# A change to a kernel

A Trainium2 kernel in Tile for eight cores. Each change is traced through the code before it is run; then its result is given, and at the end why.

## The inputs

From the reference program:

~~~python
kernel_name = 'mk_hybrid_d1_jaxref_r8_95f911'
~~~

The reference program's inputs, by name, type and shape, before any split over the cores:

~~~text
L0_attn_a_x: bfloat16 [2, 1024, 128]
L0_attn_a_W_kv_down: bfloat16 [128, 128]
L0_attn_a_W_k_up: bfloat16 [128, 128]
L0_attn_a_W_v_up: bfloat16 [128, 128]
L0_attn_a_W_q: bfloat16 [128, 128]
L0_attn_a_W_q_rope: bfloat16 [128, 32]
L0_attn_a_W_k_rope: bfloat16 [128, 32]
L0_attn_a_W_o: bfloat16 [128, 128]
L0_attn_b_qkv_weights: bfloat16 [128, 384]
L0_ffn_router_w: bfloat16 [8, 128]
L0_ffn_w1: bfloat16 [8, 128, 512]
L0_ffn_b1: bfloat16 [8, 512]
L0_ffn_w2: bfloat16 [8, 512, 128]
L0_ffn_b2: bfloat16 [8, 128]
~~~

## The kernel

This version passes the check below.

~~~python
import numpy as np
import ml_dtypes
from concourse import mybir
import concourse.bass as bass
BF = mybir.dt.bfloat16
F32 = mybir.dt.float32
AF = mybir.ActivationFunctionType
ALU = mybir.AluOpType
AX = mybir.AxisListType
EPS = 1e-5
CAP = 257
GROUPS = [list(range(8))]
def input_shard_spec():
    return {"L0_attn_a_x": ("core_a", None, None)}
def _bf(a):
    return np.ascontiguousarray(np.asarray(a, dtype=np.float32).astype(ml_dtypes.bfloat16))
def _constants():
    p = np.arange(128)
    ident = np.eye(128)
    s2 = np.zeros((128, 128))
    for a in range(2):
        for b in range(2):
            for r in range(32):
                s2[64 + 32 * a + r, 64 + 32 * b + r] = 1
    m127 = np.eye(128)
    m127[127, :] = -1
    m127[:, 127] = 0
    blk = (p[:, None] // 64 == p[None, :] // 64) * 1.0
    hma = np.where(p[:, None] < 64, (p[:, None] // 8 == np.arange(8)[None, :]), 1.0)
    hmb = (p[:, None] % 16 == np.arange(16)[None, :]) * 1.0
    cst = np.concatenate([ident, s2, m127, blk, hma, hmb], axis=1)
    inv = 1.0 / 10000.0 ** (np.arange(0, 32, 2, dtype=np.float32) / 32)
    inv = inv.astype(np.float32)
    f = np.concatenate([inv, inv])
    def table(t, head):
        ang = (t.astype(np.float32)[None, :] * f[:, None]).astype(np.float32)
        return np.concatenate([np.full((64, len(t)), head), np.cos(ang), np.sin(ang)], axis=0)
    kt = table(np.arange(1024), 1.0)
    m = np.arange(256)
    per_core = []
    for c in range(4):
        t = 128 * (m // 32) + 32 * c + m % 32
        mask = (p[:, None] <= 32 * c + np.arange(32)[None, :]) * 1.0
        pick = (p[:, None] < 16) * (p[:, None] % 8 == 2 * c + p[None, :] // 64) * 1.0
        own = (p[:, None] == 32 * c + np.arange(32)[None, :]) * 1.0
        per_core.append(np.concatenate([table(t, 0.0), mask, pick, own], axis=1))
    j = p % 64
    q = 1.0 / 64
    cf = np.stack([j * q, j * q**2 - q, -q + 0 * j, j * q**3 - q**2, -q**2 + 0 * j,
                   (p < 64) * q**3, (p >= 64) * q**3, (p == 0) * 1.0, (p == 64) * 1.0,
                   np.full(128, EPS), np.full(128, -0.5)] + [np.full(128, -0.5)] * 5, axis=1)
    return _bf(cst), _bf(kt), _bf(np.stack(per_core)), np.ascontiguousarray(cf.astype(np.float32))
def kernel(tc, ins, outs):
    nc = tc.nc
    x = ins["L0_attn_a_x"]
    out = outs[0]
    cst_np, kt_np, pc_np, cf_np = _constants()
    cst_d = nc.inline_tensor(cst_np, name="cst")
    kt_d = nc.inline_tensor(kt_np, name="ktab")
    pc_d = nc.inline_tensor(pc_np, name="percore")
    cf_d = nc.inline_tensor(cf_np, name="cf")
    pid = nc.partition_id()
    c = pid % 4
    r0 = (pid // 4) * 4
    with tc.sbuf_pool(name="sb", bufs=1) as sb, \
            tc.sbuf_pool(name="wk", bufs=2) as wk, \
            tc.psum_pool(name="big", bufs=2) as big, \
            tc.psum_pool(name="hp", bufs=2) as hp, \
            tc.psum_pool(name="sm", bufs=2) as sm, \
            tc.manual_schedule():
        def t(shape, dt, name):
            return sb.tile(shape, dt, name=name)
        def w(shape, dt, name, bufs=2):
            return wk.tile(shape, dt, name=name, bufs=bufs)
        def ps(shape, dt=F32):
            return sm.tile(shape, dt, name="ps")
        def ph(shape, dt=F32):
            return hp.tile(shape, dt, name="ph")
        def psbig(shape):
            return big.tile(shape, F32, name="pb")
        V, A, P, PE = nc.vector, nc.scalar, nc.gpsimd, nc.tensor
        xb = t([128, 8, 128], BF, "xb")
        xv = x[0].rearrange("(a p) d -> p a d", p=128)
        cst = t([128, 536], BF, "cst_s")
        wd = t([128, 128], BF, "wd")
        fr = t([128, 320], BF, "fr")
        wq = t([128, 160], BF, "wq")
        kt = t([128, 1024], BF, "kt")
        pc = t([128, 448], BF, "pc")
        cf = t([128, 16], F32, "cf")
        nc.sync.dma_start(out=xb[:, 0:4, :], in_=xv[:, 0:4, :])
        A.dma_start(out=wd[:], in_=ins["L0_attn_a_W_kv_down"][:, :])
        A.dma_start(out=cst[:], in_=cst_d[:, :])
        P.dma_start(out=wq[:, 0:128], in_=ins["L0_attn_a_W_q"][:, :])
        P.dma_start(out=wq[:, 128:160], in_=ins["L0_attn_a_W_q_rope"][:, :])
        A.dma_start(out=fr[:, 0:128], in_=ins["L0_attn_a_W_k_up"][:, :])
        A.dma_start(out=fr[:, 128:160], in_=ins["L0_attn_a_W_k_rope"][:, :])
        A.dma_start(out=fr[:, 192:320], in_=ins["L0_attn_a_W_v_up"][:, :])
        nc.sync.dma_start(out=pc[:], in_=pc_d[bass.ds(c, 1), :, :].rearrange("o p f -> p (o f)"))
        nc.sync.dma_start(out=xb[:, 4:8, :], in_=xv[:, 4:8, :])
        nc.sync.dma_start(out=kt[:, 0:512], in_=kt_d[:, 0:512])
        nc.sync.dma_start(out=kt[:, 512:1024], in_=kt_d[:, 512:1024])
        nc.sync.dma_start(out=cf[:], in_=cf_d[:, :])
        wo = t([128, 128], BF, "wo")
        nc.sync.dma_start(out=wo[:], in_=ins["L0_attn_a_W_o"][:, :])
        rw = t([8, 128], BF, "rw")
        nc.sync.dma_start(out=rw[:], in_=ins["L0_ffn_router_w"][:, :])
        w1 = t([128, 8, 512], BF, "w1")
        w1b = t([127, 8, 512], BF, "w1b")
        w1d = ins["L0_ffn_w1"]
        nc.sync.dma_start(out=w1[0:127, :, :], in_=w1d[:, 0:127, :].rearrange("e d h -> d e h"))
        nc.sync.dma_start(out=w1[127:128, :, :], in_=ins["L0_ffn_b1"][:, :].unsqueeze(0))
        nc.sync.dma_start(out=w1b[:], in_=w1d[:, 127:128, :].rearrange("e o h -> o e h").broadcast_to([127, 8, 512]))
        wqkv = t([128, 384], BF, "wqkv")
        nc.sync.dma_start(out=wqkv[:], in_=ins["L0_attn_b_qkv_weights"][:, :])
        w2 = t([128, 8, 4, 128], BF, "w2")
        nc.sync.dma_start(out=w2[:], in_=ins["L0_ffn_w2"][:, :, :].rearrange("e (k p) d -> p e k d", k=4))
        b2 = t([1, 8, 128], BF, "b2")
        nc.sync.dma_start(out=b2[:], in_=ins["L0_ffn_b2"][:, :].unsqueeze(0))
        ident, s2, m127, blk = (cst[:, 128 * i:128 * i + 128] for i in range(4))
        hmas, hmbs = cst[:, 512:520], cst[:, 520:536]
        mask, pick, own = pc[:, 256:288], pc[0:16, 288:416], pc[:, 416:448]
        wqa = t([128, 2, 128], BF, "wqa")
        wqr = t([128, 128], BF, "wqr")
        P.memset(wqa[:], 0.0)
        P.memset(wqr[:], 0.0)
        va = t([128, 8, 16, 9], BF, "va")
        P.memset(va[:, :, :, 8:9], 1.0)
        hma = t([128, 8, 128], BF, "hma")
        hmb = t([128, 16, 128], BF, "hmb")
        ones = t([128, 128], BF, "ones")
        onesf = t([128, 128], F32, "onesf")
        pt = [t([128, 4, 16, 128], BF, "pt0"), t([128, 8, 16, 128], BF, "pt1")]
        zf = [t([128, 128], BF, f"zf{i}") for i in range(2)]
        nh = t([128, 4], F32, "nh")
        V.memset(nh[:], -0.5)
        epst = t([128, 1], F32, "epst")
        V.memset(epst[:], EPS)
        dum = t([128, 1], F32, "dum")
        def rstd(mv, n, name):
            ve = w([128, n], F32, "ve" + name)
            V.tensor_scalar_add(ve[:], mv[:, :, 1], EPS)
            r = w([128, n], F32, "rs" + name)
            P.tensor_tensor(r[:], ve[:], nh[:, 0:n], ALU.pow)
            return r
        def stats(srcs, name):
            n = len(srcs)
            st = w([128, n, 6], F32, "st" + name)
            mv = w([128, n, 2], F32, "mv" + name)
            for a, s in enumerate(srcs):
                V.bn_stats(st[:, a, :], s)
            for a in range(n):
                V.bn_aggr(mv[:, a, :], st[:, a, :])
            return mv
        tp = ps([128, 128], BF)
        PE.transpose(tp[:], wd[:], ident)
        wdT = t([128, 128], BF, "wdT")
        A.copy(wdT[:], tp[:])
        P.tensor_copy(wqr[:, 64:96], wq[:, 128:160])
        P.tensor_copy(wqr[:, 112:128], wq[:, 128:144])
        P.tensor_copy(wqa[:, :, 0:64], wq[:, 0:128].rearrange("p (g f) -> p g f", g=2))
        P.tensor_copy(hma[:], hmas.unsqueeze(2).broadcast_to([128, 8, 128]))
        V.tensor_scalar_mul(wqr[:, 96:112], wq[:, 144:160], -1.0)
        A.activation(out=dum[:], in_=epst[:], func=AF.Sqrt)
        mv0 = stats([xb[:, a, :] for a in range(4)], "x")
        sd = w([128, 4], F32, "sd")
        A.activation(out=sd[:], in_=mv0[:, :, 1], func=AF.Sqrt, bias=epst[:])
        r0_ = w([128, 4], F32, "r0_")
        V.reciprocal(r0_[:], sd[:])
        A.activation(out=dum[:], in_=sd[:, 0:1], func=AF.Exp)
        P.tensor_scalar_mul(fr[:, 160:176], fr[:, 144:160], -1.0)
        P.tensor_copy(fr[:, 176:192], fr[:, 128:144])
        fp = ps([128, 320])
        PE.matmul(fp[:], lhsT=wdT[:], rhs=fr[:], start=True, stop=True)
        wka = t([128, 2, 128], BF, "wka")
        wva = t([128, 128], BF, "wva")
        A.copy(wka[:, :, 0:64], fp[:, 0:128].rearrange("p (g f) -> p g f", g=2))
        A.copy(wka[:, :, 64:128], fp[:, 128:192].unsqueeze(1).broadcast_to([128, 2, 64]))
        A.copy(wva[:], fp[:, 192:320])
        ztA = t([128, 1024], BF, "ztA")
        ka = t([128, 2, 1024], BF, "ka")
        zo = t([128, 2, 128], BF, "zo")
        qa = [t([128, 2, 8, 128], BF, f"qa{i}") for i in range(2)]
        zz = [t([128, 4, 128], BF, f"zz{q}") for q in range(2)]
        def z_norm(q, mv, r, a, eng):
            eng.tensor_scalar(zz[q][:, a, :], xb[:, 4 * q + a, :], mv[:, a, 0:1], r[:, a:a + 1], ALU.subtract, ALU.mult)
        def own_z(hf, eng_copy):
            tz = ph([128, 128])
            for i in range(4):
                PE.matmul(tz[:, 32 * i:32 * i + 32], lhsT=zz[hf][:, i, :], rhs=own, start=(i == 0), stop=(i == 3), skip_group_check=True)
            eng_copy(zo[:, hf, :], tz[:])
        def q_proj(hf):
            qp = ps([128, 128])
            PE.matmul(qp[:], lhsT=wqr[:], rhs=zo[:, hf, :], start=True, stop=True)
            pr = w([128, 128], BF, "pr")
            V.tensor_mul(pr[:], qp[:], pc[:, 128 * hf:128 * hf + 128])
            return pr
        def q_sum(hf, pr, eng_copy):
            qp2 = ps([128, 2, 128])
            for g in range(2):
                PE.matmul(qp2[:, g, :], lhsT=wqa[:, g, :], rhs=zo[:, hf, :], start=(g == 0), stop=False, skip_group_check=True)
            for g in range(2):
                PE.matmul(qp2[:, g, :], lhsT=s2, rhs=pr[:], start=False, stop=True, skip_group_check=True)
            qb = w([128, 2, 128], BF, "qb")
            eng_copy(qb[:], qp2[:])
            return qb
        def q_expand(hf, qb, g):
            V.tensor_mul(qa[hf][:, g], qb[:, g].unsqueeze(1).broadcast_to([128, 8, 128]), hma[:])
        def z_trans(q, eng_copy):
            tz = ps([128, 4, 128], BF)
            for a in range(4):
                PE.transpose(tz[:, a, :], zz[q][:, a, :], ident)
            eng_copy(ztA[:, 512 * q:512 * q + 512], tz[:].rearrange("p a f -> p (a f)"))
        def k_proj(q, g):
            kp = ph([128, 512])
            PE.matmul(kp[:], lhsT=wka[:, g, :], rhs=ztA[:, 512 * q:512 * q + 512], start=True, stop=True)
            V.tensor_mul(ka[:, g, 512 * q:512 * q + 512], kp[:], kt[:, 512 * q:512 * q + 512])
        def v_proj(q, eng_copy):
            vp = ph([128, 4, 128])
            for a in range(4):
                J = 4 * q + a
                PE.matmul(vp[:, a, :], lhsT=ztA[:, 128 * J:128 * J + 128], rhs=wva[:], start=True, stop=True)
            eng_copy(va[:, 4 * q:4 * q + 4, :, 0:8], vp[:].rearrange("p a (h f) -> p a h f", h=16))
        def drain(*gens):
            live = list(gens)
            while live:
                live = [g for g in live if next(g, StopIteration) is not StopIteration]
        for a in range(4):
            z_norm(0, mv0, r0_, a, V)
        own_z(0, V.tensor_copy)
        z_trans(0, A.copy)
        pr = q_proj(0)
        k_proj(0, 0)
        qb = q_sum(0, pr, A.copy)
        k_proj(0, 1)
        q_expand(0, qb, 0)
        q_expand(0, qb, 1)
        mv1 = stats([xb[:, 4 + a, :] for a in range(4)], "x")
        v_proj(0, A.copy)
        def pool_fills():
            for J, n in ((1, 32), (2, 64), (3, 96)):
                P.memset(pt[0][:, J, :, 0:n], 0.0)
            P.memset(ones[:], 1.0)
            P.memset(onesf[:], 1.0)
            for J, n in ((1, 32), (2, 64), (3, 96)):
                P.memset(pt[1][:, J + 4, :, 0:n], 0.0)
            for i in range(2):
                P.memset(zf[i][:, 127:128], 1.0)
        pool_fills()
        wqb = t([128, 128], BF, "wqb")
        wkb = t([128, 8, 2, 32], BF, "wkb")
        def pool_late():
            P.tensor_copy(hmb[:], hmbs.unsqueeze(2).broadcast_to([128, 16, 128]))
            P.tensor_copy(wqb[:].rearrange("d (b h) -> d b h", b=8), wqkv[:, 0:128].rearrange("d (h b) -> d b h", b=8))
            P.memset(wkb[:], 0.0)
            for par in range(2):
                P.tensor_copy(wkb[:, :, par, 16 * par:16 * par + 16], wqkv[:, 128:256].rearrange("d (h j) -> d j h", j=8))
        class Attn:
            def __init__(self, k_lhsT, q_rhs, scale, pre=None):
                self.k, self.q, self.scale, self.pre = k_lhsT, q_rhs, scale, pre
                self.units = []
                for hf in range(2):
                    b = 4 * hf
                    tri = [("p", b, 0), ("p", b, 2), ("p", b + 1, 2), ("s", b + 1, b + 3), ("p", b + 2, 2)]
                    full = [("p", J, il) for J in range(b) for il in (0, 2)]
                    done = [[], [b], [], [b + 1], [b + 2, b + 3]] + [[J] if il else [] for _, J, il in full]
                    for u, d in zip(tri + full, done):
                        self.units.append((hf, u, d))
                self.acc = [None, None]
                self.n = [0, 0]
            def front(self, idx):
                hf, (kind, J, o), _ = self.units[idx]
                P_ = pt[hf]
                if kind == "p":
                    s = psbig([128, 16, 64])
                    for g in range(2):
                        PE.matmul(s[:, 8 * g:8 * g + 8, :], lhsT=self.k(g, J), rhs=self.q(hf, g, 32 * o, 64), start=True, stop=True)
                    A.activation(out=P_[:, J, :, 32 * o:32 * o + 64], in_=s[:], func=AF.Exp, scale=self.scale)
                else:
                    s = psbig([128, 2, 16, 32])
                    for u, JJ in enumerate((J, o)):
                        il = JJ - 4 * hf
                        for g in range(2):
                            PE.matmul(s[:, u, 8 * g:8 * g + 8, :], lhsT=self.k(g, JJ), rhs=self.q(hf, g, 32 * il, 32), start=True, stop=True)
                    for u, JJ in enumerate((J, o)):
                        il = JJ - 4 * hf
                        A.activation(out=P_[:, JJ, :, 32 * il:32 * il + 32], in_=s[:, u], func=AF.Exp, scale=self.scale)
            def domask(self, idx):
                hf, (kind, J, o), _ = self.units[idx]
                for JJ, il in ([(J, o)] if kind == "p" else [(J, J - 4 * hf), (o, o - 4 * hf)]):
                    if JJ == 4 * hf + il:
                        sl = pt[hf][:, JJ, :, 32 * il:32 * il + 32]
                        V.tensor_mul(sl, sl, mask.unsqueeze(1).broadcast_to([128, 16, 32]))
            def back(self, idx):
                hf, _, dn = self.units[idx]
                nJ = 4 if hf == 0 else 8
                for J in dn:
                    if self.acc[hf] is None:
                        self.acc[hf] = ph([128, 16, 9])
                    acc = self.acc[hf]
                    first = self.n[hf] == 0
                    self.n[hf] += 1
                    for h in range(16):
                        PE.matmul(acc[:, h, :], lhsT=pt[hf][:, J, h, :], rhs=va[:, J, h, :], start=(first and h == 0), stop=(self.n[hf] == nJ), skip_group_check=True)
                return self.n[hf] == nJ and dn
            def run(self, sides, post):
                N = len(self.units)
                for idx in range(N):
                    self.front(idx)
                    sides[:] = [g for g in sides if next(g, StopIteration) is not StopIteration]
                    if idx:
                        self.domask(idx - 1)
                        if self.back(idx - 1):
                            sides.append(post(0))
                drain(*sides)
        rT = t([128, 8], BF, "rT")
        xr = [t([128, 128], F32, f"xr{i}") for i in range(2)]
        def router_weights():
            tpr = ps([128, 8], BF)
            PE.transpose(tpr[:], rw[:], ident[0:8, 0:8])
            rT0 = t([128, 8], BF, "rT0")
            V.tensor_copy(rT0[:], tpr[:])
            yield
            rp2 = ps([128, 8])
            PE.matmul(rp2[:], lhsT=m127, rhs=rT0[:], start=True, stop=True)
            V.tensor_copy(rT[:], rp2[:])
            yield
        def w1_prep():
            for e in range(8):
                V.tensor_sub(w1[0:127, e], w1[0:127, e], w1b[:, e])
                yield
        class Moe:
            def __init__(self, tag):
                self.tag = tag
                self.zT = [None, None]
                self.sc = t([128, 2, 8], F32, "sc" + tag)
                self.SCT = [t([16, 8, 128], BF, f"SCT{tag}{i}") for i in range(2)]
                self.s0 = t([128, 512], F32, "s0" + tag)
                self.y = [None, None]
                self.bc = [None, None]
            def front(self, hf, src):
                mv = stats([src[:]], "m")
                r = rstd(mv, 1, "m")
                V.tensor_scalar(zf[hf][:, 0:127], src[:, 0:127], mv[:, 0, 0:1], r[:, 0:1], ALU.subtract, ALU.mult)
                yield
                tz = ps([128, 128], BF)
                PE.transpose(tz[:], zf[hf][:], ident)
                self.zT[hf] = w([128, 128], BF, "zT")
                V.tensor_copy(self.zT[hf][:], tz[:])
                yield
                lp = ps([128, 8])
                PE.matmul(lp[:], lhsT=self.zT[hf][:], rhs=rT[:], start=True, stop=True)
                nm = w([128, 1], F32, "nm")
                V.tensor_reduce(nm[:], lp[:], axis=AX.X, op=ALU.max)
                V.tensor_scalar_mul(nm[:], nm[:], -0.5)
                th = w([128, 8], F32, "th")
                A.activation(out=th[:], in_=lp[:], func=AF.Tanh, scale=0.5, bias=nm[:])
                yield
                V.tensor_scalar(th[:], th[:], -1.0, 1.0, ALU.mult, ALU.add)
                V.reciprocal(th[:], th[:])
                ex = w([128, 8], F32, "ex")
                V.tensor_scalar(ex[:], th[:], 2.0, -1.0, ALU.mult, ALU.add)
                sm_ = w([128, 1], F32, "sm_")
                V.tensor_reduce(sm_[:], ex[:], axis=AX.X, op=ALU.add)
                V.reciprocal(sm_[:], sm_[:])
                sf = w([128, 8], F32, "sf")
                V.tensor_scalar_mul(sf[:], ex[:], sm_[:, 0:1])
                hl = w([128, 16], BF, "hl")
                V.tensor_copy(hl[:, 0:8], sf[:])
                V.tensor_sub(hl[:, 8:16], sf[:], hl[:, 0:8])
                tl = ps([16, 128], BF)
                PE.transpose(tl[:], hl[:], ident)
                hT = w([16, 128], BF, "hT")
                V.tensor_copy(hT[:], tl[:])
                with tc.collective(replica_groups=GROUPS, shared_outs=[self.SCT[hf][:]], sems=1) as cc:
                    inc = cc.remote_dma_broadcast_einops(self.SCT[hf][:], hT[:], remote_sem=cc.sems[0], repeat="R p f -> S p R f")
                    cc.wait_inc(cc.sems[0], inc, acquire=[self.SCT[hf][:]])
                V.tensor_add(self.sc[:, hf, :], hl[:, 0:8], hl[:, 8:16])
                yield
            def spread(self, hf):
                bc = ps([128, 4, 128])
                PE.matmul(bc[:], lhsT=pick, rhs=self.SCT[hf][:, bass.ds(r0, 4), :], start=True, stop=True)
                if hf == 0:
                    V.tensor_copy(self.s0[:], bc[:].rearrange("p a f -> p (a f)"))
                self.bc[hf] = bc
                yield
            def search(self):
                q = 1.0 / 64
                junk = w([128, 512], BF, "junk")
                junka = w([128, 512], BF, "junka")
                cand = cf[:, 0:1]
                lo = None
                for rnd in range(3):
                    cd = w([128, 1], F32, "cd")
                    ca = w([128, 1], F32, "ca")
                    A.activation(out=junka[:], in_=self.bc[1][:].rearrange("p a f -> p (a f)"), func=AF.Sign, scale=-1.0, bias=cand, accum_out=ca[:])
                    V.tensor_scalar(junk[:], self.s0[:], cand, None, ALU.is_ge, ALU.add, accum_out=cd[:])
                    ind = w([128, 1], BF if rnd < 2 else F32, f"ind{rnd // 2}")
                    V.scalar_tensor_tensor(ind[:], cd[:], 2.0, ca[:], ALU.mult, ALU.is_gt)
                    nn = ps([128, 2])
                    if rnd < 2:
                        PE.matmul(nn[:, 0:1], lhsT=blk, rhs=ind[:], start=True, stop=True)
                        base, dec = (cf[:, 1:2], cf[:, 2:3]) if rnd == 0 else (None, None)
                        cn = w([128, 1], F32, "cn")
                        if rnd == 0:
                            V.tensor_scalar(cn[:], nn[:, 0:1], q, cf[:, 1:2], ALU.mult, ALU.add)
                            lo = w([128, 2], F32, "lo1")
                            V.tensor_scalar(lo[:, 0:1], nn[:, 0:1], q, cf[:, 2:3], ALU.mult, ALU.add)
                            V.tensor_add(lo[:, 1:2], lo[:, 0:1], cf[:, 3:4])
                        else:
                            V.tensor_scalar(cn[:], nn[:, 0:1], q * q, lo[:, 1:2], ALU.mult, ALU.add)
                            lo2 = w([128, 1], F32, "lo2")
                            V.tensor_scalar(lo2[:], nn[:, 0:1], q * q, -q * q - q ** 3, ALU.mult, ALU.add)
                            V.tensor_add(lo2[:], lo2[:], lo[:, 0:1])
                            lp2 = w([128, 2], F32, "lp2")
                            V.tensor_scalar_mul(lp2[:], cf[:, 7:9], lo2[:, 0:1])
                        cand = cn[:, 0:1]
                        yield
                    else:
                        m2 = w([128, 2], F32, "m2")
                        V.tensor_scalar_mul(m2[:], cf[:, 5:7], ind[:, 0:1])
                        PE.matmul(nn[:], lhsT=onesf[:], rhs=lp2[:], start=True, stop=False)
                        PE.matmul(nn[:], lhsT=onesf[:], rhs=m2[:], start=False, stop=True)
                        tr = w([128, 2], F32, "tr")
                        V.tensor_copy(tr[:], nn[:])
                        yield
                TH = w([128, 8, 2], F32, "TH")
                with tc.collective(replica_groups=GROUPS, shared_outs=[TH[:]], sems=1) as cc:
                    inc = cc.remote_dma_broadcast_einops(TH[:], tr[:], remote_sem=cc.sems[0], repeat="R p f -> S p R f")
                    cc.wait_inc(cc.sems[0], inc, acquire=[TH[:]])
                self.gate = w([128, 2, 8], F32, "gate")
                thv = TH[:, bass.ds(r0, 4), :].rearrange("p r e -> p (r e)")
                V.tensor_tensor(self.gate[:], self.sc[:], thv.unsqueeze(1).broadcast_to([128, 2, 8]), ALU.is_ge)
                V.tensor_mul(self.gate[:], self.gate[:], self.sc[:])
                yield
            def ffn(self, hf):
                y = self.y[hf] = psbig([128, 8, 128])
                for q in range(2):
                    PE.matmul(y[:, 4 * q:4 * q + 4, :], lhsT=ones[0:1, :], rhs=b2[:, 4 * q:4 * q + 4, :], start=True, stop=False, skip_group_check=True)
                gs = {}
                def second(e):
                    for k in range(4):
                        PE.matmul(y[:, e, :], lhsT=gs[e][:, k, :], rhs=w2[:, e, k, :], start=False, stop=(e % 4 == 3 and k == 3), skip_group_check=True)
                for e in range(8):
                    h = ph([128, 4, 128])
                    for k in range(4):
                        PE.matmul(h[:, k, :], lhsT=w1[:, e, 128 * k:128 * k + 128], rhs=self.zT[hf][:], start=True, stop=True)
                    gs[e] = w([128, 4, 128], BF, "g", bufs=3)
                    A.activation(out=gs[e][:], in_=h[:], func=AF.Gelu)
                    if e:
                        second(e - 1)
                    yield
                second(7)
                yield
            def combine(self, hf, last=None):
                for e in range(8):
                    dst = last if (last is not None and e == 7) else xr[hf][:]
                    V.scalar_tensor_tensor(dst, self.y[hf][:, e, :], self.gate[:, hf, e:e + 1], xr[hf][:], ALU.mult, ALU.add)
        def layer(att, sides, normalize, tag):
            moe = Moe(tag)
            def post(hf):
                acc = att.acc[hf]
                rec = w([128, 16], F32, "rec")
                V.reciprocal(rec[:], acc[:, :, 8])
                yield from normalize(hf, acc, rec, moe)
                if hf == 0:
                    yield from moe.spread(0)
            att.run(sides, post)
            f0 = moe.ffn(0)
            next(f0)
            att.back(len(att.units) - 1)
            p1 = post(1)
            for g in (p1, f0) * 4:
                next(g, None)
            while next(p1, StopIteration) is not StopIteration:
                next(f0, None)
            f1 = moe.ffn(1)
            sp = moe.spread(1)
            next(f0, None)
            next(sp)
            next(f0, None)
            next(f1, None)
            drain(f0)
            next(f1, None)
            drain(sp)
            se = moe.search()
            for _ in range(4):
                next(se)
                next(f1, None)
                next(f1, None)
            drain(f1, se)
            return moe
        SCA = 1.0 / float(np.sqrt(40.0))
        attA = Attn(lambda g, J: ka[:, g, 128 * J:128 * J + 128], lambda hf, g, lo_, n: qa[hf][:, g, :, lo_:lo_ + n], SCA)
        def normA(hf, acc, rec, moe):
            ob = w([128, 16, 8], BF, "ob")
            V.tensor_mul(ob[:], acc[:, :, 0:8], rec[:].unsqueeze(2).broadcast_to([128, 16, 8]))
            yield
            to = ps([128, 128], BF)
            PE.transpose(to[:], ob[:].rearrange("p h f -> p (h f)"), ident)
            oT = w([128, 128], BF, "oT")
            V.tensor_copy(oT[:], to[:])
            yield
            x1 = ps([128, 128])
            for i in range(4):
                PE.matmul(x1[32 * i:32 * i + 32, :], lhsT=own, rhs=xb[:, 4 * hf + i, :], start=True, stop=False, skip_group_check=True)
            PE.matmul(x1[:], lhsT=oT[:], rhs=wo[:], start=False, stop=True, skip_group_check=True)
            V.tensor_copy(xr[hf][:], x1[:])
            yield from moe.front(hf, xr[hf])
        def startup_rest():
            r1 = rstd(mv1, 4, "x")
            for a in range(4):
                z_norm(1, mv1, r1, a, V)
            yield
            z_trans(1, A.copy)
            own_z(1, V.tensor_copy)
            yield
            k_proj(1, 0)
            pr1 = q_proj(1)
            yield
            k_proj(1, 1)
            qb1 = q_sum(1, pr1, V.tensor_copy)
            yield
            q_expand(1, qb1, 0)
            q_expand(1, qb1, 1)
            v_proj(1, A.copy)
            yield
            yield from router_weights()
            pool_late()
            yield from w1_prep()
        moeA = layer(attA, [startup_rest()], normA, "a")
        zbt = t([128, 2, 128], BF, "zbt")
        qB = [t([128, 16, 128], BF, f"qB{i}") for i in range(2)]
        zB = t([128, 1024], BF, "zB")
        zBv = zB[:].rearrange("d (h i c r) -> d h c i r", h=2, i=4, c=4)
        def to_b(hf):
            moeA.combine(hf)
            mv = stats([xr[hf][:]], "m")
            r = rstd(mv, 1, "m")
            zb = w([128, 128], BF, "zb")
            V.tensor_scalar(zb[:], xr[hf][:], mv[:, 0, 0:1], r[:, 0:1], ALU.subtract, ALU.mult)
            tz = ps([128, 128], BF)
            PE.transpose(tz[:], zb[:], ident)
            V.tensor_copy(zbt[:, hf, :], tz[:])
            zall = t([128, 8, 128], BF, f"zall{hf}")
            with tc.collective(replica_groups=GROUPS, shared_outs=[zall[:]], sems=1) as cc:
                inc = cc.remote_dma_broadcast_einops(zall[:], zbt[:, hf, :], remote_sem=cc.sems[0], repeat="R p f -> S p R f")
                cc.wait_inc(cc.sems[0], inc, acquire=[zall[:]])
            return zall
        def q_b(hf):
            qp = ps([128, 128])
            PE.matmul(qp[:], lhsT=wqb[:], rhs=zbt[:, hf, :], start=True, stop=True)
            qb = w([128, 128], BF, "qbB")
            A.copy(qb[:], qp[:])
            V.tensor_mul(qB[hf][:], qb[:].unsqueeze(1).broadcast_to([128, 16, 128]), hmb[:])
        def z_b(hf, zall):
            V.tensor_copy(zBv[:, hf], zall[:, bass.ds(r0, 4), :].rearrange("d c (i r) -> d c i r", i=4))
        za0 = to_b(0)
        za1 = to_b(1)
        q_b(0)
        z_b(0, za0)
        z_b(1, za1)
        zBb = zB[:].rearrange("d (j b) -> d b j", b=8)
        kB = t([128, 8, 128], BF, "kB")
        def k_b(J, eng_copy):
            kp = ps([128, 128])
            for b in range(8):
                PE.matmul(kp[32 * (b // 2):32 * (b // 2) + 32, :], lhsT=wkb[:, J, b % 2, :], rhs=zBb[:, b, :], start=(b % 2 == 0), stop=(b % 2 == 1), skip_group_check=True)
            eng_copy(kB[:, J, :], kp[:])
        def v_b(q, eng_copy):
            vp = ps([128, 4, 128])
            for a in range(4):
                J = 4 * q + a
                PE.matmul(vp[:, a, :], lhsT=zB[:, 128 * J:128 * J + 128], rhs=wqkv[:, 256:384], start=True, stop=True)
            eng_copy(va[:, 4 * q:4 * q + 4, :, 0:8], vp[:].rearrange("p a (h f) -> p a h f", h=16))
        def rest_b():
            k_b(1, V.tensor_copy)
            yield
            v_b(0, V.tensor_copy)
            yield
            k_b(2, V.tensor_copy)
            k_b(3, V.tensor_copy)
            yield
            q_b1()
            k_b(4, V.tensor_copy)
            yield
            k_b(5, V.tensor_copy)
            k_b(6, V.tensor_copy)
            yield
            k_b(7, V.tensor_copy)
            v_b(1, V.tensor_copy)
            yield
        def q_b1():
            qp = ps([128, 128])
            PE.matmul(qp[:], lhsT=wqb[:], rhs=zbt[:, 1, :], start=True, stop=True)
            qb = w([128, 128], BF, "qbB")
            V.tensor_copy(qb[:], qp[:])
            V.tensor_mul(qB[1][:], qb[:].unsqueeze(1).broadcast_to([128, 16, 128]), hmb[:])
        k_b(0, A.copy)
        SCB = 1.0 / float(np.sqrt(8.0))
        attB = Attn(lambda g, J: kB[:, J, :], lambda hf, g, lo_, n: qB[hf][:, 8 * g:8 * g + 8, lo_:lo_ + n], SCB)
        def normB(hf, acc, rec, moe):
            of = w([128, 16, 8], F32, "of")
            V.tensor_mul(of[:], acc[:, :, 0:8], rec[:].unsqueeze(2).broadcast_to([128, 16, 8]))
            V.tensor_add(xr[hf][:], xr[hf][:], of[:].rearrange("p h f -> p (h f)"))
            yield from moe.front(hf, xr[hf])
        moeB = layer(attB, [rest_b()], normB, "b")
        fo = t([128, 2, 128], BF, "fo")
        for hf in range(2):
            moeB.combine(hf, fo[:, hf, :])
            fin = t([128, 8, 128], BF, f"fin{hf}")
            with tc.collective(replica_groups=GROUPS, shared_outs=[fin[:]], sems=1) as cc:
                inc = cc.remote_dma_broadcast_einops(fin[:], fo[:, hf, :], remote_sem=cc.sems[0], repeat="R p f -> S p R f")
                cc.wait_inc(cc.sems[0], inc, acquire=[fin[:]])
            for i in range(4):
                for b in range(2):
                    dst = out[b, 512 * hf + 128 * i:512 * hf + 128 * i + 128, :].rearrange("(c r) d -> r c d", c=4)
                    eng = (nc.sync, nc.scalar)[b]
                    eng.dma_start(out=dst, in_=fin[32 * i:32 * i + 32, 4 * b:4 * b + 4, :])
~~~

## The check

Each version is built for the chip and then run in the instruction-level simulator with its race detector on. The run must end, and the outputs must be finite and agree with the reference within bounds. A version can fail by a data race, a semaphore race, a deadlock, NaN or inf, wrong values, a read of memory that it has not written, or a refusal by the build. The simulator fills memory that was never written with NaN and refuses most reads of bytes that still belong to an earlier tile. Tile gives a tile its slot at its first write; tiles of one tag take their slots in the order in which the code first writes them, while other ready work may be reordered; a deadlock over slots is found when the kernel is built.

## Change 1, to the kernel above

~~~diff
--- before.py
+++ after.py
@@ -91,13 +91,17 @@
         nc.sync.dma_start(out=xb[:, 0:4, :], in_=xv[:, 0:4, :])
         A.dma_start(out=wd[:], in_=ins["L0_attn_a_W_kv_down"][:, :])
         A.dma_start(out=cst[:], in_=cst_d[:, :])
+        epst = t([128, 1], F32, "epst")
+        V.memset(epst[:], EPS)
+        dum = t([128, 1], F32, "dum")
         P.dma_start(out=wq[:, 0:128], in_=ins["L0_attn_a_W_q"][:, :])
         P.dma_start(out=wq[:, 128:160], in_=ins["L0_attn_a_W_q_rope"][:, :])
         A.dma_start(out=fr[:, 0:128], in_=ins["L0_attn_a_W_k_up"][:, :])
+        A.activation(out=dum[:], in_=epst[:], func=AF.Sqrt)
         A.dma_start(out=fr[:, 128:160], in_=ins["L0_attn_a_W_k_rope"][:, :])
         A.dma_start(out=fr[:, 192:320], in_=ins["L0_attn_a_W_v_up"][:, :])
+        nc.sync.dma_start(out=xb[:, 4:8, :], in_=xv[:, 4:8, :])
         nc.sync.dma_start(out=pc[:], in_=pc_d[bass.ds(c, 1), :, :].rearrange("o p f -> p (o f)"))
-        nc.sync.dma_start(out=xb[:, 4:8, :], in_=xv[:, 4:8, :])
         nc.sync.dma_start(out=kt[:, 0:512], in_=kt_d[:, 0:512])
         nc.sync.dma_start(out=kt[:, 512:1024], in_=kt_d[:, 512:1024])
         nc.sync.dma_start(out=cf[:], in_=cf_d[:, :])
@@ -134,9 +138,6 @@
         zf = [t([128, 128], BF, f"zf{i}") for i in range(2)]
         nh = t([128, 4], F32, "nh")
         V.memset(nh[:], -0.5)
-        epst = t([128, 1], F32, "epst")
-        V.memset(epst[:], EPS)
-        dum = t([128, 1], F32, "dum")
         def rstd(mv, n, name):
             ve = w([128, n], F32, "ve" + name)
             V.tensor_scalar_add(ve[:], mv[:, :, 1], EPS)
@@ -161,15 +162,19 @@
         P.tensor_copy(wqa[:, :, 0:64], wq[:, 0:128].rearrange("p (g f) -> p g f", g=2))
         P.tensor_copy(hma[:], hmas.unsqueeze(2).broadcast_to([128, 8, 128]))
         V.tensor_scalar_mul(wqr[:, 96:112], wq[:, 144:160], -1.0)
-        A.activation(out=dum[:], in_=epst[:], func=AF.Sqrt)
-        mv0 = stats([xb[:, a, :] for a in range(4)], "x")
-        sd = w([128, 4], F32, "sd")
-        A.activation(out=sd[:], in_=mv0[:, :, 1], func=AF.Sqrt, bias=epst[:])
+        mvs, rs_ = [], []
+        for q in range(2):
+            mv = stats([xb[:, 4 * q + a, :] for a in range(4)], f"x{q}")
+            sd = w([128, 4], F32, f"sd{q}")
+            A.activation(out=sd[:], in_=mv[:, :, 1], func=AF.Sqrt, bias=epst[:])
+            mvs.append(mv)
+            if q == 0:
+                sd0 = sd
         r0_ = w([128, 4], F32, "r0_")
-        V.reciprocal(r0_[:], sd[:])
-        A.activation(out=dum[:], in_=sd[:, 0:1], func=AF.Exp)
+        V.reciprocal(r0_[:], sd0[:])
         P.tensor_scalar_mul(fr[:, 160:176], fr[:, 144:160], -1.0)
         P.tensor_copy(fr[:, 176:192], fr[:, 128:144])
+        A.activation(out=dum[:], in_=sd[:, 0:1], func=AF.Exp)
         fp = ps([128, 320])
         PE.matmul(fp[:], lhsT=wdT[:], rhs=fr[:], start=True, stop=True)
         wka = t([128, 2, 128], BF, "wka")
@@ -204,8 +209,18 @@
             qb = w([128, 2, 128], BF, "qb")
             eng_copy(qb[:], qp2[:])
             return qb
-        def q_expand(hf, qb, g):
-            V.tensor_mul(qa[hf][:, g], qb[:, g].unsqueeze(1).broadcast_to([128, 8, 128]), hma[:])
+        def q_expand(hf, qb, u, g=None):
+            for gg in (range(2) if g is None else (g,)):
+                V.tensor_mul(qa[hf][:, gg, :, 64 * u:64 * u + 64], qb[:, gg, 64 * u:64 * u + 64].unsqueeze(1).broadcast_to([128, 8, 64]), hma[:, :, 0:64])
+        def k_first():
+            kp = ph([128, 2, 128])
+            for g in range(2):
+                PE.matmul(kp[:, g, :], lhsT=wka[:, g, :], rhs=ztA[:, 0:128], start=True, stop=True)
+            V.tensor_mul(ka[:, :, 0:128], kp[:], kt[:, 0:128].unsqueeze(1).broadcast_to([128, 2, 128]))
+        def k_rest(g):
+            kp = ph([128, 384])
+            PE.matmul(kp[:], lhsT=wka[:, g, :], rhs=ztA[:, 128:512], start=True, stop=True)
+            V.tensor_mul(ka[:, g, 128:512], kp[:], kt[:, 128:512])
         def z_trans(q, eng_copy):
             tz = ps([128, 4, 128], BF)
             for a in range(4):
@@ -226,17 +241,19 @@
             while live:
                 live = [g for g in live if next(g, StopIteration) is not StopIteration]
         for a in range(4):
-            z_norm(0, mv0, r0_, a, V)
+            z_norm(0, mvs[0], r0_, a, V)
         own_z(0, V.tensor_copy)
         z_trans(0, A.copy)
         pr = q_proj(0)
-        k_proj(0, 0)
+        r1_ = w([128, 4], F32, "r1_")
+        V.reciprocal(r1_[:], sd[:])
         qb = q_sum(0, pr, A.copy)
-        k_proj(0, 1)
+        k_first()
         q_expand(0, qb, 0)
+        z_norm(1, mvs[1], r1_, 0, V)
+        z_norm(1, mvs[1], r1_, 1, V)
         q_expand(0, qb, 1)
-        mv1 = stats([xb[:, 4 + a, :] for a in range(4)], "x")
-        v_proj(0, A.copy)
+        k_rest(0)
         def pool_fills():
             for J, n in ((1, 32), (2, 64), (3, 96)):
                 P.memset(pt[0][:, J, :, 0:n], 0.0)
@@ -310,8 +327,8 @@
                     sides[:] = [g for g in sides if next(g, StopIteration) is not StopIteration]
                     if idx:
                         self.domask(idx - 1)
-                        if self.back(idx - 1):
-                            sides.append(post(0))
+                    if idx > 1 and self.back(idx - 2):
+                        sides.append(post(0))
                 drain(*sides)
         rT = t([128, 8], BF, "rT")
         xr = [t([128, 128], F32, f"xr{i}") for i in range(2)]
@@ -445,11 +462,14 @@
                     h = ph([128, 4, 128])
                     for k in range(4):
                         PE.matmul(h[:, k, :], lhsT=w1[:, e, 128 * k:128 * k + 128], rhs=self.zT[hf][:], start=True, stop=True)
-                    gs[e] = w([128, 4, 128], BF, "g", bufs=3)
+                    gs[e] = w([128, 4, 128], BF, "g", bufs=4)
                     A.activation(out=gs[e][:], in_=h[:], func=AF.Gelu)
-                    if e:
-                        second(e - 1)
                     yield
+                    if e > 1:
+                        second(e - 2)
+                        yield
+                second(6)
+                yield
                 second(7)
                 yield
             def combine(self, hf, last=None):
@@ -468,6 +488,7 @@
             att.run(sides, post)
             f0 = moe.ffn(0)
             next(f0)
+            att.back(len(att.units) - 2)
             att.back(len(att.units) - 1)
             p1 = post(1)
             for g in (p1, f0) * 4:
@@ -508,10 +529,11 @@
             V.tensor_copy(xr[hf][:], x1[:])
             yield from moe.front(hf, xr[hf])
         def startup_rest():
-            r1 = rstd(mv1, 4, "x")
-            for a in range(4):
-                z_norm(1, mv1, r1, a, V)
-            yield
+            k_rest(1)
+            z_norm(1, mvs[1], r1_, 2, V)
+            v_proj(0, A.copy)
+            yield
+            z_norm(1, mvs[1], r1_, 3, V)
             z_trans(1, A.copy)
             own_z(1, V.tensor_copy)
             yield
~~~

### Trace

**1. The diff, hunk by hunk.**
- DMA block: `epst`, its memset, `dum` and a Sqrt activation move up; the DMAs for `xb[:, 4:8]` and `pc` swap on the sync queue.
- Statistics: a loop over `q` makes tags `stx0/1`, `mvx0/1`, `sd0/1`; `mv0`, `mv1` become `mvs`.
- `q_expand` now splits by 64 columns `u`; `k_first` (ph, [128,2,128]) and `k_rest` (ph, [128,384]) are new.
- Startup: `r1_` is new; `k_proj(0, *)` and the early `v_proj(0)` go; two z_norms of half 1 come earlier.
- `Attn.run`: `back` lags by two units instead of one.
- `ffn`: `second` lags by two, more yields, tag `g` has 4 buffers.
- `layer`: an added `att.back(len - 2)`.
- `startup_rest`: takes over `k_rest(1)` and `v_proj(0)`, and keeps z_norms 2 and 3.

**2. First activation.** `V.memset(epst[:], EPS)` stands before `A.activation(out=dum[:], in_=epst[:], func=AF.Sqrt)`, and `t` is defined above both. Tile orders the VectorE write before the ScalarE read. The later Exp into `dum` writes the same tile in order. Both DMAs on sync write disjoint tiles, and their readers wait on them. This closes.

**3. Statistics names.** After the loop `sd` is the q=1 tile and `sd0` the q=0 tile. `r0_` is the reciprocal of `sd0`; `r1_` comes from `V.reciprocal(r1_[:], sd[:])`, so half 1. Is a stale `mv1`, `mv0` or `rstd(mv1…)` left? `startup_rest` now uses `mvs[1]` and `r1_`, and the z_norm loop uses `mvs[0]`. The new module-level `mv` and `q` are shadowed by locals in `rstd`, `search`, `front` and `to_b`. Half 1 changes from `pow` to Sqrt with bias EPS plus reciprocal, the same function of the variance. This holds.

**4. Does every K and Q column exist before its score?** `qa[0]` is [128,2,8,128]; `q_expand(0, qb, 0)` fills columns 0:64 for both g, and `q_expand(0, qb, 1)` fills 64:128. `hma` is constant along its last axis, so `hma[:, :, 0:64]` serves both. The calls `q_expand(1, qb1, 0)` and `(…, 1)` now mean u, and again cover both g.

`k_first` fills `ka[:, :, 0:128]` for both g; `k_rest(0)` fills g=0, 128:512. `k_rest(1)` is in the first side step, after `front(0)`. Units of hf 0 are p(0,0), p(0,2), p(1,2), s(1,3), p(2,2). Units 0 and 1 read only J=0. Unit 2 is the first to read J=1, and comes after the side step of trip 0. Closed by `k_rest(1)` heading `startup_rest`.

**5. PSUM of the new projections.** `k_first` puts two matmuls with start=True in one bank, 1 KiB in all. The Trainium skill's PSUM page says such a matmul clears bits over the bank, not data; neither half is accumulated into later, so g=0 keeps its values. The multiply has one PSUM input, `kp`, and one SBUF input, `kt`, broadcast to [128,2,128], matching the output. Legal.

**6. Half 1 normalization.** `zz[1]` rows 0 and 1 are written in startup, row 2 in side step 0, row 3 in side step 1 just before `z_trans(1)` and `own_z(1)`. All four precede the readers. The yield count before `k_proj(1, 0)` is still two, so k_proj falls at trips 2 and 3, and q_expand and v_proj(1) at trip 4. Unit 5, the first with hf 1, is fronted at trip 5 and finds `qa[1]` and `ka[.., 512:]`.

**7. The lag in `run`.** N = 5 + 13 = 18. At idx, `domask(idx-1)` is followed by `back(idx-2)`.
- idx 3: `back(1)`, J=0; the diagonal of unit 0 was masked at idx 1.
- idx 5: `back(3)`, J=1, both its pieces masked by idx 4 (unit 3's diagonals there).
- idx 6: `back(4)`, J=2 and 3, n reaches 4, `post(0)` is appended; unit 4 was masked at idx 5.
- idx 17: `back(15)`.

Is a unit left out? `back(16)` and `back(17)` follow in `layer`; unit 16 is (J=3, il=0) with an empty list, unit 17 brings n[1] to 8. Unit 17 needs no mask. `va[0:4]` is written at trip 0, before `back(1)`; in layer B, `v_b(0)` runs at trip 1 and `v_b(1)` at trip 5, before `back(6)` at idx 8. Nothing missing.

**8. Slots of ph.** There are two. `acc[0]` takes one at idx 3. `v_proj(1)` at idx 4 takes the other and leaves by its copy. `post(0)` first runs at idx 7 and reads `acc[0]`; `acc[1]` is first written by `back(6)` at idx 8. After `run`, `acc[1]` holds one and ffn's `h` for e=0 the other, freed by its Gelu; `h` for e=1 comes after the p1 step that reads `acc[1]`. No more than two are live.

**9. Could allocation go round in fixed order rather than from free slots?** Slots are taken from a free pool at first write. The search settles it as well: `bc[1]` stays live while three `nn` tiles pass through the same two-slot tag, impossible under rotation. So live counts decide.

**10. The ffn generator and tag `g`.** Yields: e0 Y1, e1 Y2, e2 Y3, second(0) Y4, e3 Y5, second(1) Y6, … e7 Y13, second(5) Y14, second(6) Y15, second(7) Y16. All eight experts are summed once; e=3 and e=7 close the two banks.

Layer A: one call, four in the loop, two beside p1 (it has six yields) reach Y7; the next two reach Y9. Live then: g3, g4, g5. `next(f1)` takes f1's g0: four. `drain(f0)` issues second(3) before g6, giving g4, g5, g6 and f1's g0: four. Then g5, g6, g7 and f1's g0: four. Afterwards f1 alone needs at most three.

Layer B: p1 has four yields, so f0 is at Y5, then Y7 with g2, g3, g4; f1's g0 makes four, and second(2) precedes g5. Does the Gelu that waits for a slot sit before the matmul that frees it? No: each freeing `second` stands earlier on the tensor queue. It fits exactly.

**11. Rest of the layer.** `y[0]` and `y[1]` occupy the two `big` slots; both are read by `combine` before the next layer's fronts. f1 has ten yields done after the search loop and `drain(f1, se)` finishes it. `search` yields four times, as the four bare `next(se)` need. `bc[1]` is set by `next(sp)` earlier. `rT` is written by trip 6, and `post(0)` reads it at about trip 11. The collectives keep their code order on every core.

**12. Space.** Growth is one 1 KiB buffer of `g` and a few small tiles; the persistent tiles total roughly 150 KiB of about 208. No concern.

**13. Weighing.** No fault was found. The riskiest place is tag `g` at `next(f1)` with f0 unfinished: exactly four live tiles, closed by `bufs=4` and by `second(e - 2)` standing before each next `h`. Next is `ka[:, 1, 128:512]`, closed by `k_rest(1)` in side step 0. The forecast is a pass.

Verdict before the run: it passes the check (chance of passing: 88 in 100).

### Result

The version passed the check.

## Why change 1 passed

A near version read memory that it had not written, or went out of bounds:

~~~text
concourse.bass_interp.WorkerFailure: Worker process crashed during simulation: 1 (exit code 1), 2 (exit code 1), 3 (exit code 1), 4 (exit code 1), 5 (exit code 1), 6 (exit code 1), 7 (exit code 1), 8 (exit code 1)
Worker 1 raised RuntimeError: Attempt to read data for sbuf tensor qa1_223 (id: 49) accessed memory that's uninitialized
(The other workers' errors are in this exception's `raised`, and on stderr.)
~~~

From that version to this one:

~~~diff
--- before.py
+++ after.py
@@ -253,4 +253,6 @@
         z_norm(1, mvs[1], r1_, 0, V)
         z_norm(1, mvs[1], r1_, 1, V)
+        q_expand(0, qb, 1)
+        k_rest(0)
         def pool_fills():
             for J, n in ((1, 32), (2, 64), (3, 96)):
@@ -528,7 +530,4 @@
             yield from moe.front(hf, xr[hf])
         def startup_rest():
-            q_expand(0, qb, 1)
-            k_rest(0)
-            yield
             k_rest(1)
             z_norm(1, mvs[1], r1_, 2, V)
~~~

It holds because the last write of `qa[1]` is issued one trip before its first read. In `run`, `self.front(idx)` is issued before the side step of the same trip. Units 0 to 4 have hf 0; unit 5, the first with hf 1, reads `qa[1]` at the head of trip 5. `startup_rest` has exactly four yields before its `q_expand(1, qb1, 0)` and `q_expand(1, qb1, 1)`, so they fall in trip 4, with no step to spare.

The near version put `q_expand(0, qb, 1)`, `k_rest(0)` and an extra `yield` at the head of that generator. Every later step moved by one, so both `q_expand(1, …)` calls fell in trip 5, after `self.front(5)` had read `qa[1]`. That agrees with the message, which names `qa1_223` as uninitialized. This version issues the two calls in the startup block before any front and drops the `yield`.

The rule comes from the code: the writes must be issued before the read. Tile tracks dependencies through the tile's access history, so a write issued later cannot supply an earlier read. The message supplies the consequence. The other near limit, tag `g`, reaches four live tiles against `bufs=4`.

On a chip. No chip run of this version is shown, and a pass in the simulator leaves that open.

The trace in hindsight. The forecast was right. Step 6 decided it: two yields before `k_proj(1, 0)`, `q_expand` at trip 4, unit 5 at trip 5. Step 7 has one false phrase, "J=1, both its pieces masked by idx 4". J=1 has one masked piece, columns 32:64 from unit 3; its unit 2 piece, columns 64:128, is off the diagonal and `domask` skips it, while unit 3's other diagonal belongs to J=3. The conclusion stands. Step 3 calls `mv` and `q` module-level; they are locals of `kernel`, and its point about shadowing holds. In step 9, code order puts the last read of `bc[1]` before the third `nn` is written, so two `nn` tiles pass while it is still to be read; two already rule out rotation. Step 13 ranked tag `g` first; the near run shows `qa[1]` also had no slack. The result shows that this build has no deadlock over slots, the doubt of step 9, and that its tiles fit; it does not confirm the rough total of step 12.

To carry over. When a change adds or removes a `yield` in a side generator stepped once per trip, recount the trip of each later write against the `front` that first reads it, remembering that `front` comes before the side step.
